# A change to a kernel

A Trainium2 kernel in raw Bass. Each change is traced through the code before it is run; then its result is given, and at the end why.

## The inputs

From the reference program:

~~~python
kernel_name = 'mk_decoder_postln_d2_seqx_r4_07ccd0'
~~~

The reference program's inputs, by name, type and shape:

~~~text
x: float32 [16, 128, 256]
ctx_1024: float32 [16, 128, 256]
mask_Bx1x1xS2_if1: int32 [16, 1, 1, 128]
L0_attn_c_attn_w: float32 [768, 256]
L0_attn_c_attn_b: float32 [768]
L0_attn_q2l_w: float32 [32, 16]
L0_attn_q2l_b: float32 [32]
L0_attn_kv2l_w: float32 [32, 16]
L0_attn_kv2l_b: float32 [32]
L0_attn_l2o_w: float32 [16, 32]
L0_attn_l2o_b: float32 [16]
L0_attn_wqk_w: float32 [32, 32]
L0_attn_wqk_b: float32 [32]
L0_attn_cproj_w: float32 [256, 256]
L0_attn_cproj_b: float32 [256]
L0_xattn_Wq: float32 [256, 256]
L0_xattn_bq: float32 [256]
L0_xattn_Wk: float32 [256, 256]
L0_xattn_bk: float32 [256]
L0_xattn_Wv: float32 [256, 256]
L0_xattn_bv: float32 [256]
L0_xattn_ln_gamma: float32 [256]
L0_xattn_ln_beta: float32 [256]
L0_ffn_w_gate: float32 [704, 256]
L0_ffn_w_up: float32 [704, 256]
L0_ffn_w_down: float32 [256, 704]
L1_attn_w_attn: float32 [512, 256]
L1_attn_b_attn: float32 [512]
L1_attn_w_k2: float32 [256, 256]
L1_attn_b_k2: float32 [256]
L1_attn_w_proj: float32 [256, 256]
L1_attn_b_proj: float32 [256]
L1_xattn_Wq: float32 [256, 256]
L1_xattn_bq: float32 [256]
L1_xattn_Wk: float32 [256, 256]
L1_xattn_bk: float32 [256]
L1_xattn_Wv: float32 [256, 256]
L1_xattn_bv: float32 [256]
L1_xattn_Wo: float32 [256, 256]
L1_xattn_bo: float32 [256]
L1_xattn_W1: float32 [256, 1024]
L1_xattn_b1: float32 [1024]
L1_xattn_W2: float32 [1024, 256]
L1_xattn_b2: float32 [256]
L1_xattn_g1: float32 [256]
L1_xattn_be1: float32 [256]
L1_xattn_g2: float32 [256]
L1_xattn_be2: float32 [256]
L1_ffn_weight: float32 [256, 256]
L1_ffn_bias: float32 [256]
~~~

## The kernel

This version passes the check below. Parts that the changes do not touch are left out, as marked.

~~~python
from contextlib import ExitStack
import concourse.bass as bass
from concourse import mybir
P = 128
TILES, D, HEADS, HD, LAT = 16, 256, 16, 16, 32
FFN, HID = 704, 1024
KD = D // P
GROUP = 4
ITERS = TILES // GROUP
HALF = FFN // 2
FK = (FFN + P - 1) // P
GU_TILES = 2 * FFN // P
# ... lines 13 to 20 left out
BELOW = 1.0 - 2.0 ** -22
FP4 = dict(block=16, top=6.0, least=1e-12, magic=1.5 * 2.0 ** 22, shrink=BELOW)
FP6 = dict(block=32, top=7.5, least=1e-30, magic=1.5 * 2.0 ** 20, shrink=1.0)
SCALES = {"l0": LAT ** -0.5, "l1": HD ** -0.5, "x1": HD ** -0.5}
COLS = dict(latb=8, qb=2, kb=2, vb=2, l2ob=2, kv2lb=1, wqkb=1, x0qb=2, l1qb=2, l1kb=2, l1k2b=2,
            x1qb=2, x1kb=2, x1vb=2, b1=8, rowmask=2, halfmask=2)
ROWS = dict(x0kvb=512, gamma=256, beta=256, l1pb=256, bo=256, b2=256, g1=256, be1=256, g2=256,
# ... lines 28 to 49 stand in the diff
    "x0_turn_x": ["xt", "kv"], "x0_project": ["q", "m"], "x0_attend": ["o"],
    "f0_turn_x": ["xt"], "f0_up": S_BANKS, "f0_turn_h": ["t0", "t1"], "f0_down": ["o"],
    "l1_turn_x": ["xt"], "l1_project": ["qk2", "k"],
    "l1_ma": S_BANKS, "l1_ma_value": ["y"], "l1_ma_back": ["yb"],
    "x1_turn_x": ["xt", "k", "v"], "x1_project": ["q"],
    "x1_turn_h": ["xt"], "x1_up": ["h0", "h1"], "x1_down": ["o"],
    "f1_turn_x": ["xt"], "f1_out": ["o"],
# ... lines 57 to 59 left out
                        _l + "_back": ["yb"], _l + "_turn": ["yt"], _l + "_out": ["o"]})
SETUP_FILLS = (["p_lat0", "p_lat1", "p_lat2", "p_lat3", "p_g", "p_latb", "p_v", "p_vb", "p_cb", "p_bo"]
               + [f"p_gu{n}" for n in range((GU_TILES + 1) // 2)] + [f"p_dn{n}" for n in range(4)] + ["p_f"])
SCORES = ["l0_scores", "l1_scores", "x1_scores"]
BACKS = ["l0_back", "l1_back", "x1_back"]
NORMS = ["l0_out", "x0_attend", "x0_affine", "f0_down", "l1_out", "x1_out", "x1_down", "x1_affine2", "f1_out"]
# ... lines 66 to 73 stand in the diff
    if turn == ITERS:
        return [(stage, t // GROUP, t % GROUP) for slot, stage, t in TIMELINE if slot >= TURN * ITERS]
    return [(stage, t // GROUP, t % GROUP) for slot, stage, t in TIMELINE if slot // TURN == turn]
def plan_banks():
    used, where, ring = [0] * 8, {}, {}
    for n, key in enumerate(SETUP_FILLS):
        where[key] = (4 + n % 4, used[4 + n % 4])
        used[4 + n % 4] += 1
    for stage, _, b in steps_in(1):
# ... lines 83 to 85 left out
    for _, stage, t in TIMELINE:
        for name in STAGE_FILLS.get(stage, []):
            k = S_BANKS.index(name) if name in S_BANKS else ring[stage, t % GROUP, name]
# ... lines 89 to 92 left out
def of_turn(i, b, value):
    if isinstance(i, int):
        return value(i * GROUP + b)
    reg, off = i
    found = [value((turn + off) * GROUP + b) for turn in range(1, ITERS)]
# ... lines 98 to 100 left out
def at(i, stages, stage, b, n=1, j=0):
    seq = [(s, t) for _, s, t in TIMELINE if s in stages]
    return of_turn(i, b, lambda t: seq.index((stage, t)) * n + j + 1)
def decoder_kernel(nc, x, xT, ctxT, mask, cols, rows, const, bconst, c_attn, blocks, wqk, cproj,
                   x0_w, gate_up, down, l1_w, x1_w, w1, w2, fw, out):
    with ExitStack() as ctx:
        def sb(name, shape, dt=F32):
            return ctx.enter_context(nc.sbuf_tensor(name, shape, dt))
        def sem(name):
            return ctx.enter_context(nc.semaphore(name))
        bank = [ctx.enter_context(nc.psum_tensor(f"bank{k}", [P, 512], F32)) for k in range(8)]
        full = [sem(f"bank{k}_full") for k in range(8)]
        empty = [sem(f"bank{k}_empty") for k in range(8)]
# ... lines 114 to 119 left out
        w_gu = sb("w_gu", [P, KD, 2 * FFN])
# ... lines 121 to 126 left out
        colt = sb("colt", [P, sum(COLS.values())])
        rowt = sb("rowt", [P, sum(ROWS.values())])
        cst = sb("cst", [P, sum(CONST.values())])
# ... lines 130 to 134 left out
        def cut(tile, parts):
            found, start = {}, 0
            for name, n in parts.items():
# ... lines 138 to 144 left out
        x_ = sb("x_", [P, GROUP, D])
        xb_ = sb("xb_", [P, GROUP, D])
        xt_ = sb("xt_", [P, GROUP, KD, P])
        y_ = sb("y_", [P, GROUP, D])
        ct_ = sb("ct_", [P, GROUP, KD, P])
        q_ = sb("q_", [P, GROUP, 4, P])
        k_ = sb("k_", [P, GROUP, 4, P])
        v_ = sb("v_", [P, GROUP, HEADS, 32])
        next_ = sb("next_", [P, GROUP, D])
# ... lines 154 to 159 left out
        scratch = sb("scratch", [P, 2, 3 * FFN + FK * P])
# ... lines 161 to 165 left out
        peak = sb("peak", [P, GROUP, HEADS])
        inv_sum = sb("inv_sum", [P, GROUP, HEADS])
        stats = sb("stats", [P, GROUP, 6])
        mean_var = sb("mean_var", [P, GROUP, 2])
        var_eps = sb("var_eps", [P, GROUP])
        rstd = sb("rstd", [P, GROUP])
# ... lines 172 to 184 left out
        def hid(b): return sc(b, 0, FFN)
        def tnh(b): return sc(b, FFN, FFN)
        def lev(b): return sc(b, 2 * FFN, FFN)
        def hT(b): return sc(b, 3 * FFN, FK * P)
        def xlev(b): return q_[:, b, 0:2, :].rearrange("p c t -> p (c t)")
        def xpow(b): return q_[:, b, 2:4, :].rearrange("p c t -> p (c t)")
        def xqu(b): return k_[:, b, 0:2, :].rearrange("p c t -> p (c t)")
# ... lines 192 to 207 left out
        dn_src = flat[:, GU_TILES * D:GU_TILES * D + 2 * FFN]
        wf_src = flat[:, GU_TILES * D + 2 * FFN:GU_TILES * D + 2 * FFN + 2 * D]
        prob_flat = prob[:, :, :].rearrange("p a n -> p (a n)")
# ... lines 211 to 213 left out
        came = {n: sem("came_" + n) for n in (
            "cols", "rows", "const", "bconst", "c_attn", "blocks", "wqk", "cproj", "x0_w", "gate_up", "down",
            "l1_w", "x1_w", "w1", "w2", "fw")}
        came_xT = [sem(f"came_xT{h}") for h in range(2)]
        came_x = [sem(f"came_x{b}") for b in range(GROUP)]
        came_ctx = [sem(f"came_ctx{b}") for b in range(GROUP)]
        came_mask = [sem(f"came_mask{h}") for h in range(2)]
        came_next = [sem(f"came_next{b}") for b in range(GROUP)]
        stored = [sem(f"stored{b}") for b in range(GROUP)]
        cleared, set_up, quant_w, tick = sem("cleared"), sem("set_up"), sem("quant_w"), sem("tick")
        x_biased = sem("x_biased")
        q_cos, q_sin, k_cos, k_swap, k_done = (sem(n) for n in ("q_cos", "q_sin", "k_cos", "k_swap", "k_done"))
# ... lines 226 to 232 stand in the diff
            if i is None:
                return WHERE[key][0], WHERE[key][1] + 1
            stage, b, name = key
            return WHERE[stage, b, name][0], of_turn(i, b, lambda t: WHERE[stage, t, name][1] + 1)
        def wait_full(eng, i, key):
            k, value = count(i, key)
# ... lines 239 to 243 left out
        def wait_empties(eng, i, keys):
            last = {WHERE[key][0]: key for key in sorted(keys, key=lambda key: WHERE[key][1])}
            for key in last.values():
# ... lines 247 to 260 left out
        def came_by(i, first, each):
            return of_turn(i, 0, lambda t: 16 * (t // GROUP * each + first))
        def before(i, b, n):
            if b >= n:
                return i, b - n
            return (i - 1 if isinstance(i, int) else (i[0], i[1] - 1)), b + GROUP - n
        block = ctx.enter_context(nc.Block())
        @block.sync
        def _(sp):
# ... lines 270 to 282 left out
            load("down", dn_src.rearrange("p (a n) -> p a n", n=FFN), by_rows(down))
# ... lines 284 to 288 left out
            for b in range(GROUP):
# ... lines 290 to 302 left out
            def there(i, b, ahead):
                return not isinstance(i, int) or i * GROUP + b + ahead < TILES
            def l0_project(i, b):
                if there(i, b, 2):
                    wait_full(sp, i, ("l0_project", b, "v"))
                    held()
                    sp.dma_start(xtin[:, b % 2, :, :], xT_v[:, :, rows_of(i, b, 2)]).then_inc(came_xT[b % 2], 16)
            def l1_turn_x(i, b):
                sp.wait_ge(x_new, at(i, NEW_X, "f0_norm", b))
                held()
                sp.wait_ge(x_biased, at(i, BIASED, "l0_rope", b))
                held()
                sp.dma_start(next_[0:P - 1, b, :], x_[1:P, b, :]).then_inc(came_next[b], 16)
            def x1_turn_x(i, b):
                if there(i, b, 2):
                    sp.wait_ge(masked, at(i, ["x1_turn_x"], "x1_turn_x", b))
# ... lines 319 to 323 left out
            def x1_scores(i, b):
                if there(i, b, GROUP):
                    wait_full(sp, i, ("x1_turn_x", b, "v"))
                    held()
                    sp.dma_start(ct_[:, b, :, :], ctx_v[:, :, rows_of(i, b, GROUP)]).then_inc(came_ctx[b], 16)
                    sp.wait_ge(e_done, at(i, ["l1_back"], "l1_back", b))
                    held()
                    sp.dma_start(next_[:, b, :], x[rows_of(i, b, GROUP), :]).then_inc(came_x[b], 16)
            def f1_norm(i, b):
                sp.wait_ge(x_new, at(i, NEW_X, "f1_norm", b))
                held()
                sp.dma_start(out[rows_of(i, b, 0), :], x_[:, b, :]).then_inc(stored[b], 16)
            table = {"l0_project": l0_project, "l1_turn_x": l1_turn_x, "x1_turn_x": x1_turn_x,
                     "x1_scores": x1_scores, "f1_norm": f1_norm}
            for b in range(GROUP):
                sp.sem_inc(stored[b], 16)
            run(sp, table, last=ITERS - 1)
            for b in range(GROUP):
                sp.wait_ge(stored[b], 16 * ITERS + 16)
        @block.gpsimd
        def _(pool):
# ... lines 345 to 353 left out
            def bias(stage, term, source, wait):
                def f(i, b):
                    wait(i, b)
                    pool.tensor_tensor(xb_[:, b, :], source(b), term, ALU.add).then_inc(x_biased, 1)
                return f
            def x_after(norm):
                return lambda i, b: pool.wait_ge(x_new, at(i, NEW_X, norm, b))
# ... lines 361 to 369 left out
            def l0_rope(i, b):
                pool.wait_ge(came_x[b], came_by(i, 1, 1))
                pool.tensor_tensor(xb_[:, b, :], next_[:, b, :], cproj_bias, ALU.add).then_inc(x_biased, 1)
                wait_empty(pool, i, ("l0_project", b, "ql"))
                pool.tensor_tensor(rows4(qs(b)), rows4(ql(b)), wide(con["sin_q"], 4), ALU.mult).then_inc(q_sin, 1)
                wait_empty(pool, i, ("l0_project", b, "kl"))
# ... lines 376 to 382 stand in the diff
                                       long(q_scale[:, b % 2, at0:at0 + nb], block), ALU.mult)\
                        .then_inc(dequant, 1)
                return f
            def affine2(i, b):
                bias("x1_affine2", row["be2"], lambda b: x_[:, b, :],
                     lambda i, b: wait_empty(pool, i, ("x1_down", b, "o")))(i, b)
                root("x1_affine2")(i, b)
            table = {s: root(s) for s in NORMS}
            table.update({
                "l0_rope": l0_rope, "x1_affine2": affine2,
                "x0_project": bias("x0_project", row["beta"], lambda b: x_[:, b, :], x_after("l0_norm")),
                "l1_project": bias("l1_project", proj_bias, lambda b: x_[:, b, :], x_after("f0_norm")),
                "x1_project": bias("x1_project", wo_bias, lambda b: x_[:, b, :], x_after("l1_norm")),
# ... lines 396 to 404 stand in the diff
        def _(act):
            def copy(i, key, dst, part=None):
                src = wait_full(act, i, key)[:, :] if part is None else part(wait_full(act, i, key))
                emptied(act.activation(dst, src, ACT.Copy), key)
            for j in range(2):
                copy(None, f"p_lat{j}", w_qlat[:, :, j * D:(j + 1) * D], lambda t: rows2(t[:, :]))
# ... lines 411 to 420 left out
            copy(None, "p_dn3", w_dn[0:FFN - 5 * P, 5, :], lambda t: t[0:FFN - 5 * P, 0:D])
# ... lines 422 to 425 left out
            def l0_project(i, b):
                for name, dst, off in (("ql", ql(b), 0), ("kl", kl(b), 4)):
                    if b >= 2 and name == "kl":
                        act.wait_ge(k_done, at(i, ["l0_rope"], "l0_rope", b - 2))
                    src = wait_full(act, i, ("l0_project", b, name))
# ... lines 431 to 433 left out
                    emptied(ins, ("l0_project", b, name))
                copy(i, ("l0_project", b, "v"), v_[:, b, :, 0:HD],
                     lambda t: t[:, 0:D].rearrange("p (h d) -> p h d", h=HEADS))
            def l0_latent(i, b):
                src = wait_full(act, i, ("l0_latent", b, "q"))
                emptied(act.activation(q_[:, b, :, :], rows4(src[:, :]), ACT.Identity, bias=col["wqkb"]),
                        ("l0_latent", b, "q"))
# ... lines 441 to 464 left out
            def f0_up(i, b):
                for j in range(2):
                    src = wait_full(act, i, ("f0_up", b, S_BANKS[j]))
                    act.activation(tnh(b)[:, j * HALF:(j + 1) * HALF], src[:, 0:HALF], ACT.Tanh, scale=0.5)\
                        .then_inc(tanhed, 1)
            def f0_turn_h(i, b):
                copy(i, ("f0_turn_h", b, "t0"), hT(b)[:, 0:512])
                copy(i, ("f0_turn_h", b, "t1"), hT(b)[:, 512:768], lambda t: t[:, 0:256])
            def l1_turn_x(i, b):
                turn("l1_turn_x", "xt")(i, b)
                act.wait_ge(x_new, at(i, NEW_X, "f0_norm", b))
                act.activation(v_[:, b, :, 0:HD], x_[:, b, :].rearrange("p (h d) -> p h d", h=HEADS), ACT.Copy)\
                    .then_inc(v_copied, 1)
            def l1_project(i, b):
                key = ("l1_project", b, "qk2")
# ... lines 480 to 483 left out
                wait_full(act, i, ("l1_project", b, "k"))
# ... lines 485 to 488 left out
            def x1_turn_x(i, b):
                turn("x1_turn_x", "xt")(i, b)
                copy(i, ("x1_turn_x", b, "v"), v_[:, b, :, 0:HD],
                     lambda t: t[:, 0:D].rearrange("p (h d) -> p h d", h=HEADS))
            def x1_up(i, b):
                src = wait_full(act, i, ("x1_up", b, "h0"))
# ... lines 495 to 497 left out
                emptied(ins, ("x1_up", b, "h0"))
            table = {
                "l0_project": l0_project, "l0_latent": l0_latent,
                "l0_scores": exps("l0"), "l1_scores": exps("l1"), "x1_scores": exps("x1"),
                "l0_mix": mix("l0"), "l1_mix": mix("l1"), "x1_mix": mix("x1"),
                "l0_value": value("l0_value", yt_), "l1_value": value("l1_value", yt_),
                "x1_value": value("x1_value", yt_), "l1_ma_value": value("l1_ma_value", ymt_),
                "l0_turn": turn("l0_turn", "yt"), "l1_turn": turn("l1_turn", "yt"), "x1_turn": turn("x1_turn", "yt"),
                "x0_turn_x": turn("x0_turn_x", "xt"), "f0_turn_x": turn("f0_turn_x", "xt"),
                "f1_turn_x": turn("f1_turn_x", "xt"), "x1_turn_h": turn("x1_turn_h", "xt"),
                "x0_project": q_out("x0_project", lambda b, m: x0q(b)[:, m * P:(m + 1) * P], col["x0qb"]),
                "x1_project": q_out("x1_project", lambda b, m: q_[:, b, m, :], col["x1qb"]),
                "f0_up": f0_up, "f0_turn_h": f0_turn_h, "l1_turn_x": l1_turn_x, "l1_project": l1_project,
                "x1_turn_x": x1_turn_x, "x1_up": x1_up,
            }
            run(act, table)
        @block.vector
        def _(dve):
# ... lines 516 to 538 left out
            step("v_bias", dve.memset(q_inv[:, :, :], 0.0))
            for j in range(2):
                step(f"v_wide{j}", dve.tensor_scalar(v_wide[:, j, :], ones, v_bias[:, j:j + 1], None, ALU.mult))
            src = wait_full(dve, None, "p_cb")
            emptied(dve.tensor_tensor(cproj_bias, src[:, 0:D], row["cpb"], ALU.add), "p_cb")
            step("cproj_bias", dve.memset(peak[:, :, :], 0.0))
# ... lines 545 to 551 stand in the diff
                    return ap.rearrange("p (a k) -> p a k", k=block)
                link(dve.tensor_reduce(top, blocked(src), AX_X, ALU.max, apply_absolute_value=True))
                link(dve.tensor_scalar(scale, top, 1.0 / kind["top"], kind["least"], ALU.mult, ALU.max))
# ... lines 555 to 560 stand in the diff
                link(dve.tensor_tensor(to, to, power, ALU.subtract))
            linked = [0]
            def link_w(ins):
                linked[0] += 1
                ins.then_inc(quant_w, 1)
                dve.wait_ge(quant_w, linked[0])
            pieces = [(gu_src[:, s * D:min(s + 4, GU_TILES) * D], FP4, "gate_up") for s in range(0, GU_TILES, 4)]
            pieces += [(dn_src[:, a * FFN:(a + 1) * FFN], FP4, "down") for a in range(2)]
            pieces += [(wf_src, FP6, "fw")]
# ... lines 570 to 576 stand in the diff
            def moments(i, stage, b):
                dve.bn_stats(stats[:, b, :], y_[:, b, :]).then_inc(parted, 1)
                dve.wait_ge(parted, at(i, NORMS, stage, b))
                dve.sem_inc(tick, 1)
                dve.bn_aggr(mean_var[:, b, :], stats[:, b, :]).then_inc(varied, 1)
            def residual(stage, other):
                def f(i, b):
                    key = (stage, b, "o")
                    src = wait_full(dve, i, key)
                    if other is xb_:
                        name = {"l0_out": "l0_rope", "l1_out": "l1_project", "x1_out": "x1_project",
                                "x1_down": "x1_turn_h", "f1_out": "f1_turn_x"}[stage]
                        dve.wait_ge(x_biased, at(i, BIASED, name, b))
                    emptied(dve.tensor_tensor(y_[:, b, :], src[:, 0:D], other[:, b, :], ALU.add), key)
                    wait_empty(dve, i, key)
                    moments(i, stage, b)
                return f
            def norm(stage, of):
                def f(i, b):
                    dve.wait_ge(rooted, at(i, NORMS, of, b))
                    if stage == "l0_norm":
                        dve.wait_ge(stored[b], came_by(i, 1, 1))
                    if stage == "f1_norm":
                        pass
                    dve.tensor_scalar(x_[:, b, :], y_[:, b, :], mean_var[:, b, 0:1], rstd[:, b:b + 1],
                                      ALU.subtract, ALU.mult).then_inc(x_new, 1)
                return f
            def affine_norm(stage, of, gain, plus, biased):
                def f(i, b):
# ... lines 606 to 613 left out
                    if stage != "x1_affine1":
# ... lines 615 to 617 left out
            def l0_rope(i, b):
                wait_empty(dve, i, ("l0_project", b, "ql"))
                dve.tensor_tensor(rows4(qc(b)), rows4(ql(b)), wide(con["cos"], 4), ALU.mult).then_inc(q_cos, 1)
                wait_empty(dve, i, ("l0_project", b, "kl"))
                dve.sem_inc(tick, 1)
                dve.stream_shuffle(kw(b), kl(b), [n ^ 1 for n in range(32)]).then_inc(k_swap, 1)
                dve.wait_ge(k_swap, at(i, ["l0_rope"], "l0_rope", b, 2, 0))
                dve.tensor_tensor(rows4(kw(b)), rows4(kw(b)), wide(con["sin_k"], 4), ALU.mult).then_inc(k_swap, 1)
                dve.wait_ge(k_swap, at(i, ["l0_rope"], "l0_rope", b, 2, 1))
                dve.wait_ge(k_cos, at(i, ["l0_rope"], "l0_rope", b))
# ... lines 628 to 668 left out
                return f
            def x0_turn_x(i, b):
                key = ("x0_turn_x", b, "kv")
                src = wait_full(dve, i, key)
                emptied(dve.tensor_tensor(x0kv(b), src[:, :], row["x0kvb"], ALU.add), key)
            def x0_project(i, b):
# ... lines 675 to 690 stand in the diff
                    part = slice(j * HALF, (j + 1) * HALF)
                    emptied(dve.scalar_tensor_tensor(out=hid(b)[:, part], in0=tnh(b)[:, part], scalar=1.0,
                                                     in1=bank[j][:, 0:HALF], op0=ALU.add, op1=ALU.mult),
                            ("f0_up", b, S_BANKS[j]))
                for j in range(2):
                    wait_empty(dve, i, ("f0_up", b, S_BANKS[j]))
                    part = slice(j * HALF, (j + 1) * HALF)
                    src = wait_full(dve, i, ("f0_up", b, S_BANKS[2 + j]))
# ... lines 699 to 707 stand in the diff
                for m in range(KD):
                    for e in range(2):
                        ins = dve.tensor_scalar(k_[:, b, 2 * e + m, :], src[:, m * P:(m + 1) * P],
                                                col["l1kb"][:, m:m + 1], col["rowmask"][:, e:e + 1],
                                                ALU.add, ALU.mult)
                emptied(ins, key)
                wait_empty(dve, i, ("l1_project", b, "qk2"))
                dve.scalar_tensor_tensor(out=qa(b), in0=q_[:, b, 0:2, :], scalar=0.02,
                                         in1=q_[:, b, 0:2, :], op0=ALU.mult, op1=ALU.min).then_inc(qa_done, 1)
            def l1_ma(i, b):
                for r in range(4):
                    src = wait_full(dve, i, ("l1_ma", b, S_BANKS[r]))
                    emptied(dve.tensor_tensor(rows4(ma_[:, r, :]), rows4(src[:, :]), wide(con["below"], 4),
                                              ALU.mult), ("l1_ma", b, S_BANKS[r]))
            def l1_ma_back(i, b):
                key = ("l1_ma_back", b, "yb")
# ... lines 724 to 726 left out
            def x1_turn_x(i, b):
# ... lines 728 to 734 left out
                dve.wait_ge(masked, at(i, ["x1_turn_x"], "x1_turn_x", b))
                key = ("x1_turn_x", b, "k")
# ... lines 737 to 742 left out
                emptied(ins, key)
            def x1_up(i, b):
                src = wait_full(dve, i, ("x1_up", b, "h1"))
                for c in range(4):
                    ins = dve.tensor_scalar(ff(b, 4 + c), src[:, c * P:(c + 1) * P],
                                            col["b1"][:, 4 + c:5 + c], 0.0, ALU.add, ALU.max)
# ... lines 749 to 755 stand in the diff
                "l0_back": back("l0"), "l1_back": back("l1"), "x1_back": back("x1"),
                "l0_out": residual("l0_out", xb_), "l0_norm": norm("l0_norm", "l0_out"),
                "x0_turn_x": x0_turn_x, "x0_project": x0_project, "x0_attend": residual("x0_attend", x_),
# ... lines 759 to 765 stand in the diff
                "x1_turn_x": x1_turn_x, "x1_out": residual("x1_out", xb_),
                "x1_affine1": affine_norm("x1_affine1", "x1_out", row["g1"], lambda b: row["be1"], None),
                "x1_up": x1_up, "x1_down": residual("x1_down", xb_),
# ... lines 769 to 775 stand in the diff
        def _(pe):
            def free(i, key):
                if i is None:
                    k, n = WHERE[key]
                else:
                    stage, b, name = key
# ... lines 782 to 791 left out
            for part, name in enumerate(("q", "k")):
# ... lines 793 to 804 left out
            for part, name in enumerate(("q", "k")):
# ... lines 806 to 823 left out
            pe.wait_ge(came["x1_w"], 16)
            for key, lhs, w in (("p_cb", v_wide, w_cproj[:, :, :]), ("p_bo", x1v_wide, w_x1[:, :, 3 * D:4 * D])):
                dst = free(None, key)
                for k in range(KD):
                    ins = mm(dst[:, 0:D], lhs[:, k, :], w[:, k, :], k == 0, k == 1)
                filled(ins, key)
# ... lines 830 to 843 stand in the diff
                    size = min(P, FFN - c * P)
                    for a in range(2):
# ... lines 846 to 852 stand in the diff
                    ins = pe.transpose(dst[:, (2 * k + a) * P:(2 * k + a + 1) * P],
                                       wf_src[:, a * D + k * P:a * D + (k + 1) * P], ident)
            filled(ins, "p_f")
            for n in ("wqk", "bconst"):
                pe.wait_ge(came[n], 16)
            for n, k in (("p_v", 0), ("p_dn3", 0), ("p_f", 0)):
# ... lines 859 to 876 left out
            def l0_project(i, b):
                pe.wait_ge(came_xT[b % 2], came_by(i, b // 2 + 1, 2))
                xin = xtin[:, b % 2, :, :]
                dst = free(i, ("l0_project", b, "ql"))
                filled(features(dst, w_qlat, 0, 4, xin), ("l0_project", b, "ql"))
                dst = free(i, ("l0_project", b, "kl"))
                filled(features(dst, w_klat, 0, 4, xin), ("l0_project", b, "kl"))
                dst = free(i, ("l0_project", b, "v"))
                filled(tokens(dst, xin, w_v0, 0, D), ("l0_project", b, "v"))
            def l0_latent(i, b):
                key = ("l0_latent", b, "q")
                pe.wait_ge(q_cos, at(i, ["l0_rope"], "l0_rope", b))
                pe.wait_ge(q_sin, at(i, ["l0_rope"], "l0_rope", b))
# ... lines 890 to 892 left out
            def scores(layer):
                stage = layer + "_scores"
                def f(i, b):
                    if layer == "l0":
                        pe.wait_ge(k_done, at(i, ["l0_rope"], "l0_rope", b))
                        wait_empty(pe, i, ("l0_latent", b, "q"))
                    elif layer == "l1":
                        wait_empties(pe, i, [("l1_project", b, "qk2"), ("l1_project", b, "k")])
                    else:
                        wait_empties(pe, i, [("x1_project", b, "q"), ("x1_turn_x", b, "k")])
# ... lines 903 to 921 left out
            def weigh(dst, values, weights):
                for c in range(4):
                    for r in range(4):
                        ins = mm(dst[32 * r:32 * r + 32, c * P:(c + 1) * P], values[:, 4 * c + r, :],
                                 weights[:, r, c * P:(c + 1) * P])
                return ins
            def value(layer):
                def f(i, b):
                    key = (layer + "_value", b, "y")
                    keys = [(layer + "_mix", b, f"t{r}") for r in range(4)]
                    if layer == "l1":
                        pe.wait_ge(v_copied, at(i, ["l1_turn_x"], "l1_turn_x", b))
                    else:
                        keys.append(("l0_project" if layer == "l0" else "x1_turn_x", b, "v"))
# ... lines 936 to 944 left out
            def turn(layer):
                last = "l1_ma_back" if layer == "l1" else layer + "_back"
# ... lines 947 to 957 left out
            def turn_x(i, stage, norm, b):
                pe.wait_ge(x_new, at(i, NEW_X, norm, b))
                turn_tile(i, (stage, b, "xt"), x_[:, b, :])
            def x0_turn_x(i, b):
                if isinstance(i, int) and i + b == 0:
                    pe.wait_ge(came["x0_w"], 16)
                turn_x(i, "x0_turn_x", "l0_norm", b)
                pe.wait_ge(came_ctx[b], came_by(i, 1, 1))
                dst = free(i, ("x0_turn_x", b, "kv"))
                filled(tokens(dst, ct_[:, b, :, :], w_x0, D, 2 * D), ("x0_turn_x", b, "kv"))
            def x0_project(i, b):
                wait_empty(pe, i, ("x0_turn_x", b, "xt"))
                dst = free(i, ("x0_project", b, "q"))
                filled(features(dst, w_x0, 0, KD, xt_[:, b, :, :]), ("x0_project", b, "q"))
                wait_empty(pe, i, ("x0_turn_x", b, "kv"))
                dst = free(i, ("x0_project", b, "m"))
# ... lines 974 to 976 left out
                filled(ins, ("x0_project", b, "m"))
            def x0_attend(i, b):
                key = ("x0_attend", b, "o")
                wait_empties(pe, i, [("x0_project", b, "q"), ("x0_project", b, "m")])
# ... lines 981 to 984 left out
            def turn_quant(stage, quantized):
                def f(i, b):
                    pe.wait_ge(dequant, at(i, QUANTS, quantized, b))
                    turn_tile(i, (stage, b, "xt"), xqu(b))
                return f
            def f0_up(i, b):
                wait_empty(pe, i, ("f0_turn_x", b, "xt"))
                for j in range(4):
                    key = ("f0_up", b, S_BANKS[j])
# ... lines 994 to 1000 stand in the diff
                pe.transpose(dst[:, 0:P], hid(b)[:, 4 * P:5 * P], ident)
                filled(pe.transpose(dst[0:FFN - 5 * P, P:2 * P], hid(b)[:, 5 * P:FFN], ident), key)
            def f0_down(i, b):
                key = ("f0_down", b, "o")
                wait_empties(pe, i, [("f0_turn_h", b, "t0"), ("f0_turn_h", b, "t1")])
                dst = free(i, key)
                for c in range(FK):
                    size = min(P, FFN - c * P)
# ... lines 1009 to 1011 left out
            def l1_turn_x(i, b):
                if isinstance(i, int) and i + b == 0:
                    pe.wait_ge(came["l1_w"], 16)
                turn_x(i, "l1_turn_x", "f0_norm", b)
            def l1_project(i, b):
                wait_empty(pe, i, ("l1_turn_x", b, "xt"))
                dst = free(i, ("l1_project", b, "qk2"))
                filled(features(dst, w_l1, 0, 4, xt_[:, b, :, :]), ("l1_project", b, "qk2"))
                dst = free(i, ("l1_project", b, "k"))
                filled(features(dst, w_l1, 2 * D, KD, xt_[:, b, :, :]), ("l1_project", b, "k"))
            def l1_ma(i, b):
                pe.wait_ge(qa_done, at(i, ["l1_project"], "l1_project", b))
                pe.wait_ge(ka_done, at(i, ["l1_back"], "l1_back", b))
                for r in range(4):
                    free(i, ("l1_ma", b, S_BANKS[r]))
                for c in range(4):
                    for r in range(4):
                        ins = mm(bank[r][:, c * P:(c + 1) * P], ka_[32 * r:32 * r + 32, b % 2, 2 * (c % 2) + c // 2, :],
                                 q_[32 * r:32 * r + 32, b, 2 + c // 2, :])
                        if c == 3:
                            filled(ins, ("l1_ma", b, S_BANKS[r]))
            def l1_ma_value(i, b):
                key = ("l1_ma_value", b, "y")
                pe.wait_ge(e_done, at(i, ["l1_back"], "l1_back", b))
                for r in range(4):
                    wait_empty(pe, i, ("l1_ma", b, S_BANKS[r]))
                dst = free(i, key)
                filled(weigh(dst, e_[:, b % 2, :, :], ma_), key)
            def l1_ma_back(i, b):
                wait_empty(pe, i, ("l1_ma_value", b, "y"))
                turn_tile(i, ("l1_ma_back", b, "yb"), ymt_, 4)
            def x1_turn_x(i, b):
                turn_x(i, "x1_turn_x", "l1_norm", b)
                dst = free(i, ("x1_turn_x", b, "k"))
                filled(features(dst, w_x1, D, KD, ct_[:, b, :, :]), ("x1_turn_x", b, "k"))
                dst = free(i, ("x1_turn_x", b, "v"))
                filled(tokens(dst, ct_[:, b, :, :], w_x1, 2 * D, D), ("x1_turn_x", b, "v"))
            def x1_project(i, b):
                wait_empty(pe, i, ("x1_turn_x", b, "xt"))
                dst = free(i, ("x1_project", b, "q"))
                filled(features(dst, w_x1, 0, KD, xt_[:, b, :, :]), ("x1_project", b, "q"))
            def x1_turn_h(i, b):
                pe.wait_ge(affine, at(i, AFFINES, "x1_affine1", b, 2, 1))
                turn_tile(i, ("x1_turn_h", b, "xt"), y_[:, b, :])
            def x1_up(i, b):
# ... lines 1057 to 1059 left out
                wait_empty(pe, i, ("x1_turn_h", b, "xt"))
                for j in range(2):
                    dst = free(i, ("x1_up", b, f"h{j}"))
                    filled(features(dst, w_1, j * 512, 4, xt_[:, b, :, :]), ("x1_up", b, f"h{j}"))
            def x1_down(i, b):
                key = ("x1_down", b, "o")
                wait_empties(pe, i, [("x1_up", b, "h0"), ("x1_up", b, "h1")])
# ... lines 1067 to 1070 left out
            table = {
                "l0_project": l0_project, "l0_latent": l0_latent,
                "l0_scores": scores("l0"), "l1_scores": scores("l1"), "x1_scores": scores("x1"),
                "l0_mix": mix("l0"), "l1_mix": mix("l1"), "x1_mix": mix("x1"),
                "l0_value": value("l0"), "l1_value": value("l1"), "x1_value": value("x1"),
                "l0_back": back("l0"), "l1_back": back("l1"), "x1_back": back("x1"),
                "l0_turn": turn("l0"), "l1_turn": turn("l1"), "x1_turn": turn("x1"),
                "l0_out": project_out("l0_out", ("l0_turn", "yt"), w_cproj, 0),
# ... lines 1079 to 1090 stand in the diff
def kernel(**inputs):
    import ml_dtypes
    import numpy as np
    import concourse.bacc as bacc
    from concourse.bass_utils import run_bass_kernel_spmd
    g = {k: np.asarray(v) for k, v in inputs.items()}
# ... lines 1097 to 1113 left out
    inv_freq = (f4(1.0) / np.power(f4(10000.0), np.arange(0, LAT, 2, dtype=f4) / f4(LAT))).astype(f4)
# ... lines 1115 to 1134 left out
    arrays = dict(
        x=g["x"].reshape(TILES * P, D), xT=g["x"].reshape(TILES * P, D).T,
        ctxT=g["ctx_1024"].reshape(TILES * P, D).T, mask=g["mask_Bx1x1xS2_if1"].reshape(TILES, P),
# ... lines 1138 to 1148 left out
    for name, a in arrays.items():
        a = np.ascontiguousarray(a)
        feeds[f"in_{name}"] = a
        args.append(nc.dram_tensor(f"in_{name}", a.shape, mybir.dt.from_np(a.dtype), kind="ExternalInput").ap())
    args.append(nc.dram_tensor("out_0", (TILES * P, D), F32, kind="ExternalOutput").ap())
    decoder_kernel(nc, *args)
    r = run_bass_kernel_spmd(nc, [feeds], core_ids=[0])
    return np.asarray(r.results[0]["out_0"]).reshape(TILES, P, D)
~~~

## The check

Each version is built for the chip and then run in the instruction-level simulator with its race detector on. The run must end, and the outputs must be finite and agree with the reference within bounds. A version can fail by a data race, a semaphore race, a deadlock, NaN or inf, wrong values, a read of memory that it has not written, or a refusal by the build. The simulator fills memory that was never written with NaN and refuses most reads of bytes that still belong to an earlier tile.

## Change 1, to the kernel above

~~~diff
--- before.py
+++ after.py
@@ -28,22 +28,20 @@
             be2=256, fb=256, cpb=256)
 CONST = dict(ident=128, cos=128, sin_k=128, sin_q=128, blocks=128, below=128, ones=128)
 BLOCKS = dict(q=256, k=256, kT=256, l2o=256)
-STAGES = ["l0_project", "l0_rope", "l0_latent",
-          "l0_scores", "l0_mix", "l0_value", "l0_back", "l0_turn", "l0_out", "l0_norm",
-          "x0_turn_x", "x0_project", "x0_attend", "x0_affine", "x0_norm",
-          "f0_quant", "f0_turn_x", "f0_up", "f0_gate", "f0_turn_h", "f0_down", "f0_norm",
-          "l1_turn_x", "l1_project",
-          "l1_scores", "l1_mix", "l1_value", "l1_back", "l1_ma", "l1_ma_value", "l1_ma_back",
-          "l1_turn", "l1_out", "l1_norm",
-          "x1_turn_x", "x1_project",
-          "x1_scores", "x1_mix", "x1_value", "x1_back", "x1_turn", "x1_out", "x1_affine1",
-          "x1_turn_h", "x1_up", "x1_down", "x1_affine2", "x1_norm",
-          "f1_quant", "f1_turn_x", "f1_out", "f1_norm"]
-START = (0, 13, 26, 39)
-TIMELINE = sorted(((len(STAGES) * (t // GROUP) + START[t % GROUP] + s, t) for t in range(TILES)
-                   for s in range(len(STAGES))))
-TIMELINE = [(slot, STAGES[slot - len(STAGES) * (t // GROUP) - START[t % GROUP]], t) for slot, t in TIMELINE]
-TURN = len(STAGES)
+STAGES = dict(
+    l0_project=0, l0_rope=1, l0_latent=1, l0_scores=1, l0_mix=1, l0_value=1, l0_back=1, l0_turn=1,
+    l0_out=1, l0_norm=1, x0_turn_x=1, x0_project=1, x0_attend=1, x0_affine=1, x0_norm=1,
+    f0_quant=1, f0_level=1, f0_turn_x=1, f0_up=1, f0_gate=0, h_quant=1, h_level=1, f0_turn_h=2, f0_down=1,
+    f0_norm=1, l1_turn_x=1, l1_project=1, l1_scores=1, l1_mix=1, l1_value=1, l1_back=1, l1_ma=1,
+    l1_ma_value=1, l1_ma_back=1, l1_turn=1, l1_out=1, l1_norm=1, x1_turn_x=1, x1_project=1,
+    x1_scores=1, x1_mix=1, x1_value=1, x1_back=1, x1_turn=1, x1_out=1, x1_affine1=1, x1_turn_h=1,
+    x1_up=1, x1_down=1, x1_affine2=1, x1_norm=1, f1_quant=1, f1_level=1, f1_turn_x=2, f1_out=1,
+    f1_norm=1)
+SLOT = {stage: sum(list(STAGES.values())[:n + 1]) for n, stage in enumerate(STAGES)}
+STEP = -(-(max(SLOT.values()) + 1) // GROUP)
+TURN = STEP * GROUP
+TIMELINE = [(slot, list(STAGES)[n], t) for slot, t, n in sorted(
+    (STEP * t + slot, t, n) for t in range(TILES) for n, slot in enumerate(SLOT.values()))]
 S_BANKS = ["s0", "s1", "s2", "s3"]
 STAGE_FILLS = {
     "l0_project": ["ql", "kl", "v"], "l0_latent": ["q"],
@@ -66,8 +64,10 @@
 NEW_X = ["l0_norm", "x0_norm", "f0_norm", "l1_norm", "x1_norm", "f1_norm"]
 AFFINES = ["x0_affine", "x1_affine1", "x1_affine2"]
 BIASED = ["l0_rope", "x0_project", "l1_project", "x1_project", "x1_turn_h", "x1_affine2", "f1_turn_x"]
-QUANTS = ["f0_quant", "f0_gate", "f1_quant"]
-QSTEPS = 9
+QUANTS = ["f0_level", "h_level", "f1_level"]
+QUANTED = ["f0_quant", "h_quant", "f1_quant"]
+QSTEPS = dict(scaled=5, levels=4)
+W_STEPS = 10
 SETUP_STEPS = ["k2_bias", "l1pb", "x1v_wide", "g_blk", "lat_bias", "v_bias", "v_wide0", "v_wide1",
                "cproj_bias", "wo_bias"]
 def steps_in(turn):
@@ -226,7 +226,7 @@
         peaked, exped, inverse = sem("peaked"), sem("exped"), sem("inverse")
         parted, varied, eps_in, rooted = sem("parted"), sem("varied"), sem("eps_in"), sem("rooted")
         x_new, affine = sem("x_new"), sem("affine")
-        quant, dequant = sem("quant"), sem("dequant")
+        scaling, quant, dequant = sem("scaling"), sem("quant"), sem("dequant")
         tanhed, v_copied, qa_done, ka_done = sem("tanhed"), sem("v_copied"), sem("qa_done"), sem("ka_done")
         e_done, masked = sem("e_done"), sem("masked")
         def count(i, key):
@@ -376,7 +376,7 @@
                 pool.tensor_tensor(k_[:, b, :, :], rows4(kl(b)), wide(con["cos"], 4), ALU.mult).then_inc(k_cos, 1)
             def dequantize(stage, to, lev, n, block, at0):
                 def f(i, b):
-                    pool.wait_ge(quant, at(i, QUANTS, stage, b, QSTEPS, QSTEPS - 1))
+                    pool.wait_ge(quant, at(i, QUANTS, stage, b, QSTEPS["levels"], QSTEPS["levels"] - 1))
                     nb = n // block
                     pool.tensor_tensor(to(b).rearrange("p (a k) -> p a k", k=block),
                                        lev(b).rearrange("p (a k) -> p a k", k=block),
@@ -396,9 +396,9 @@
                 "x1_turn_h": bias("x1_turn_h", row["b2"], lambda b: y_[:, b, :],
                                   lambda i, b: pool.wait_ge(affine, at(i, AFFINES, "x1_affine1", b, 2, 1))),
                 "f1_turn_x": bias("f1_turn_x", row["fb"], lambda b: x_[:, b, :], x_after("x1_norm")),
-                "f0_quant": dequantize("f0_quant", xqu, xlev, D, FP4["block"], 44),
-                "f0_gate": dequantize("f0_gate", hid, lev, FFN, FP4["block"], 0),
-                "f1_quant": dequantize("f1_quant", xqu, xlev, D, FP6["block"], 44),
+                "f0_level": dequantize("f0_level", xqu, xlev, D, FP4["block"], 44),
+                "h_level": dequantize("h_level", hid, lev, FFN, FP4["block"], 0),
+                "f1_level": dequantize("f1_level", xqu, xlev, D, FP6["block"], 44),
             })
             run(pool, table)
         @block.scalar
@@ -545,7 +545,7 @@
             src = wait_full(dve, None, "p_bo")
             emptied(dve.tensor_tensor(wo_bias, src[:, 0:D], row["bo"], ALU.add), "p_bo")
             step("wo_bias", dve.memset(inv_sum[:, :, :], 0.0))
-            def levels(src, to, power, n, kind, h, at0, link):
+            def scaled(src, to, n, kind, h, at0, link):
                 nb, block = n // kind["block"], kind["block"]
                 top, scale, inv = (t[:, h, at0:at0 + nb] for t in (q_top, q_scale, q_inv))
                 def blocked(ap):
@@ -555,6 +555,7 @@
                 link(dve.reciprocal(inv, scale))
                 link(dve.tensor_scalar(inv, inv, kind["shrink"], None, ALU.mult))
                 link(dve.tensor_tensor(blocked(to), blocked(src), long(inv, block), ALU.mult))
+            def levels(to, power, kind, link):
                 link(dve.tensor_scalar(power.bitcast(I32), to.bitcast(I32), EXPONENT, None, ALU.bitwise_and))
                 link(dve.tensor_scalar(power, power, 1.0, kind["magic"], ALU.max, ALU.mult))
                 link(dve.tensor_tensor(to, to, power, ALU.add))
@@ -570,7 +571,8 @@
             for src, kind, name in pieces:
                 n = src.shape[1]
                 dve.wait_ge(came[name], 16)
-                levels(src, prob_flat[:, 0:n], prob_flat[:, 1024:1024 + n], n, kind, 0, 0, link_w)
+                scaled(src, prob_flat[:, 0:n], n, kind, 0, 0, link_w)
+                levels(prob_flat[:, 0:n], prob_flat[:, 1024:1024 + n], kind, link_w)
                 link_w(dve.tensor_tensor(src.rearrange("p (a k) -> p a k", k=kind["block"]),
                                          prob_flat[:, 0:n].rearrange("p (a k) -> p a k", k=kind["block"]),
                                          long(q_scale[:, 0, 0:n // kind["block"]], kind["block"]), ALU.mult))
@@ -675,16 +677,20 @@
                 key = ("x0_project", b, "m")
                 src = wait_full(dve, i, key)
                 emptied(dve.tensor_tensor(rows2(x0m(b)), rows2(src[:, 0:D]), wide(con["blocks"], 2), ALU.mult), key)
-            def quantize(i, stage, b, src, to, power, n, kind, at0):
+            def links(i, group, signal, stage, b, n):
                 events = [0]
                 def link(ins):
-                    ins.then_inc(quant, 1)
-                    dve.wait_ge(quant, at(i, QUANTS, stage, b, QSTEPS, events[0]))
+                    ins.then_inc(signal, 1)
+                    dve.wait_ge(signal, at(i, group, stage, b, n, events[0]))
                     events[0] += 1
-                levels(src, to, power, n, kind, b % 2, at0, link)
+                return link
+            def scale_stage(i, stage, b, src, to, n, kind, at0):
+                scaled(src, to, n, kind, b % 2, at0, links(i, QUANTED, scaling, stage, b, QSTEPS["scaled"]))
+            def level_stage(stage, to, power, kind):
+                return lambda i, b: levels(to(b), power(b), kind, links(i, QUANTS, quant, stage, b, QSTEPS["levels"]))
             def f0_quant(i, b):
                 dve.wait_ge(x_new, at(i, NEW_X, "x0_norm", b))
-                quantize(i, "f0_quant", b, x_[:, b, :], xlev(b), xpow(b), D, FP4, 44)
+                scale_stage(i, "f0_quant", b, x_[:, b, :], xlev(b), D, FP4, 44)
             def f0_gate(i, b):
                 for j in range(2):
                     dve.wait_ge(tanhed, at(i, ["f0_up"], "f0_up", b, 2, j))
@@ -699,9 +705,10 @@
                     emptied(dve.scalar_tensor_tensor(out=hid(b)[:, part], in0=hid(b)[:, part], scalar=0.5,
                                                      in1=src[:, 0:HALF], op0=ALU.mult, op1=ALU.mult),
                             ("f0_up", b, S_BANKS[2 + j]))
+            def h_quant(i, b):
                 for j in range(2):
                     wait_empty(dve, i, ("f0_up", b, S_BANKS[2 + j]))
-                quantize(i, "f0_gate", b, hid(b), lev(b), tnh(b), FFN, FP4, 0)
+                scale_stage(i, "h_quant", b, hid(b), lev(b), FFN, FP4, 0)
             def l1_project(i, b):
                 key = ("l1_project", b, "k")
                 src = wait_full(dve, i, key)
@@ -749,7 +756,7 @@
                 emptied(ins, ("x1_up", b, "h1"))
             def f1_quant(i, b):
                 dve.wait_ge(x_new, at(i, NEW_X, "x1_norm", b))
-                quantize(i, "f1_quant", b, x_[:, b, :], xlev(b), xpow(b), D, FP6, 44)
+                scale_stage(i, "f1_quant", b, x_[:, b, :], xlev(b), D, FP6, 44)
             table = {
                 "l0_rope": l0_rope,
                 "l0_scores": softmax("l0"), "l1_scores": softmax("l1"), "x1_scores": softmax("x1"),
@@ -759,7 +766,8 @@
                 "x0_affine": affine_norm("x0_affine", "x0_attend", row["gamma"], lambda b: xb_[:, b, :],
                                          "x0_project"),
                 "x0_norm": norm("x0_norm", "x0_affine"),
-                "f0_quant": f0_quant, "f0_gate": f0_gate, "f0_down": residual("f0_down", x_),
+                "f0_quant": f0_quant, "f0_level": level_stage("f0_level", xlev, xpow, FP4), "f0_gate": f0_gate,
+                "h_quant": h_quant, "h_level": level_stage("h_level", lev, tnh, FP4), "f0_down": residual("f0_down", x_),
                 "f0_norm": norm("f0_norm", "f0_down"),
                 "l1_project": l1_project, "l1_ma": l1_ma, "l1_ma_back": l1_ma_back,
                 "l1_out": residual("l1_out", xb_), "l1_norm": norm("l1_norm", "l1_out"),
@@ -769,7 +777,8 @@
                 "x1_affine2": affine_norm("x1_affine2", "x1_down", row["g2"], lambda b: xb_[:, b, :],
                                           "x1_affine2"),
                 "x1_norm": norm("x1_norm", "x1_affine2"),
-                "f1_quant": f1_quant, "f1_out": residual("f1_out", xb_), "f1_norm": norm("f1_norm", "f1_out"),
+                "f1_quant": f1_quant, "f1_level": level_stage("f1_level", xlev, xpow, FP6),
+                "f1_out": residual("f1_out", xb_), "f1_norm": norm("f1_norm", "f1_out"),
             }
             run(dve, table)
         @block.tensor
@@ -830,14 +839,14 @@
             pe.wait_ge(came["const"], 16)
             for n in range((GU_TILES + 1) // 2):
                 m = min(2, GU_TILES - 2 * n)
-                pe.wait_ge(quant_w, (QSTEPS + 1) * (2 * n // 4 + 1))
+                pe.wait_ge(quant_w, W_STEPS * (2 * n // 4 + 1))
                 dst = free(None, f"p_gu{n}")
                 for k in range(KD):
                     for t in range(m):
                         src = gu_src[:, (2 * n + t) * D + k * P:(2 * n + t) * D + (k + 1) * P]
                         ins = pe.transpose(dst[:, (k * m + t) * P:(k * m + t + 1) * P], src, ident)
                 filled(ins, f"p_gu{n}")
-            pe.wait_ge(quant_w, (QSTEPS + 1) * 5)
+            pe.wait_ge(quant_w, W_STEPS * 5)
             for n, chunks in enumerate(((0, 1), (2, 3), (4,), (5,))):
                 dst = free(None, f"p_dn{n}")
                 for s, c in enumerate(chunks):
@@ -846,7 +855,7 @@
                         ins = pe.transpose(dst[0:size, (2 * s + a) * P:(2 * s + a + 1) * P],
                                            dn_src[:, a * FFN + c * P:a * FFN + c * P + size], ident)
                 filled(ins, f"p_dn{n}")
-            pe.wait_ge(quant_w, (QSTEPS + 1) * 6)
+            pe.wait_ge(quant_w, W_STEPS * 6)
             dst = free(None, "p_f")
             for k in range(KD):
                 for a in range(2):
@@ -994,7 +1003,7 @@
                     dst = free(i, key)
                     filled(tokens(dst, xt_[:, b, :, :], w_gu, j * HALF, HALF), key)
             def f0_turn_h(i, b):
-                pe.wait_ge(dequant, at(i, QUANTS, "f0_gate", b))
+                pe.wait_ge(dequant, at(i, QUANTS, "h_level", b))
                 turn_tile(i, ("f0_turn_h", b, "t0"), hid(b), 4)
                 key = ("f0_turn_h", b, "t1")
                 dst = free(i, key)
@@ -1079,12 +1088,12 @@
                 "l1_out": project_out("l1_out", ("l1_turn", "yt"), w_l1, 3 * D),
                 "x1_out": project_out("x1_out", ("x1_turn", "yt"), w_x1, 3 * D),
                 "x0_turn_x": x0_turn_x, "x0_project": x0_project, "x0_attend": x0_attend,
-                "f0_turn_x": turn_quant("f0_turn_x", "f0_quant"), "f0_up": f0_up, "f0_turn_h": f0_turn_h,
+                "f0_turn_x": turn_quant("f0_turn_x", "f0_level"), "f0_up": f0_up, "f0_turn_h": f0_turn_h,
                 "f0_down": f0_down, "l1_turn_x": l1_turn_x, "l1_project": l1_project,
                 "l1_ma": l1_ma, "l1_ma_value": l1_ma_value, "l1_ma_back": l1_ma_back,
                 "x1_turn_x": x1_turn_x, "x1_project": x1_project, "x1_turn_h": x1_turn_h,
                 "x1_up": x1_up, "x1_down": x1_down,
-                "f1_turn_x": turn_quant("f1_turn_x", "f1_quant"),
+                "f1_turn_x": turn_quant("f1_turn_x", "f1_level"),
                 "f1_out": project_out("f1_out", ("f1_turn_x", "xt"), w_f, 0),
             }
             run(pe, table)
~~~

### Trace

1. The diff, in order.
 - `STAGES` becomes a dict of slot increments, with `SLOT`, `STEP`, `TURN` and `TIMELINE` rebuilt.
 - The groups become `QUANTS` (level stages) and `QUANTED` (scale stages). `QSTEPS` is a dict, and `W_STEPS = 10`.
 - Semaphore `scaling` is added.
 - Pool `dequantize` waits on `QSTEPS["levels"]`, and its table keys are renamed.
 - `levels` is cut into `scaled` and `levels`, and the setup loop calls both.
 - `quantize` becomes `links`, `scale_stage` and `level_stage`. `f0_gate` is cut, its tail going to `h_quant`.
 - The DVE and PE tables, the `quant_w` waits and the `dequant` waits are renamed to match.

2. Slots. The running sums give:
 - l0_project 0, l0_scores 3, l0_value 5, l0_back 6, l0_norm 9
 - x0_turn_x 10, x0_norm 14
 - f0_quant 15, f0_level 16, f0_turn_x 17, f0_up 18, f0_gate 18, h_quant 19, h_level 20, f0_turn_h 22, f0_down 23, f0_norm 24
 - l1_scores 27, l1_back 30, l1_ma 31, l1_ma_back 33, l1_turn 34, l1_norm 36
 - x1_scores 39, x1_turn 43, x1_down 48
 - f1_quant 51, f1_level 52, f1_turn_x 54, f1_norm 56

 `STEP` = ceil(57/4) = 15 and `TURN` = 60. The old values were 13 and 52.

3. Does the sort keep the two stages of slot 18 in order? The key is `(STEP * t + slot, t, n)`. f0_up has the smaller n, so it comes first, and both precede anything of tile t+1 in that slot. `list(STAGES)[n]` recovers the right name.

4. Does the register loop still see linear counts? Tile 4k+b fills slots 60k+15b to 60k+15b+56. Turns 1, 2 and 3 therefore hold the same steps, taken from groups k and k-1. For an entry at slot s >= 60, the same entry one turn later lies at s+60 >= 120. Tiles 0 to 3 end by 45+56 = 101, so each further turn adds a constant number of earlier entries, and `at` is linear from turn 1.

5. Could an offset of -2 now reach a negative tile? Stages with offset -1 are s >= 45 for b=1, s >= 30 for b=2 and s >= 15 for b=3; b=0 has none. Formerly the thresholds were old indices 39, 26 and 13, that is x1_back, l1_value and x0_affine. The new sets start at x1_affine1, l1_back and f0_quant, so no old stage gains an offset of -1. No printed line calls `before`.

6. Link counts. `scaled` links the reduce, scale, reciprocal, shrink and multiply: 5, matching `scaled=5`. `levels` links the AND, the max/mult, the add and the subtract: 4, matching `levels=4`. In setup 5+4+1 = 10 = `W_STEPS`. PE waits of 10·(2n//4+1), 50 and 60 match four gate_up pieces (11 tiles in steps of four is three; GU_TILES must be checked).

7. Checking that: `GU_TILES` = 2·704/128 = 11. The pieces start at s = 0, 4, 8, so there are three, plus two for down and one for fw: six in all. Fill n=5 waits for 10·(10//4+1) = 30. Down waits for 50 and fw for 60. These agree, and step 6's "four" was wrong.

8. Run-time links. In `scaling`, f0_quant of tile 0 waits for 1 to 5 and h_quant of tile 0 for 6 to 10. The DVE is the only incrementer, and it waits after each increment. `quant` goes the same way in fours: f0_level of tile 0 waits for 1 to 4. Pool waits for `events` index 3, which is value 4. Once it passes, the earlier `scaling` links were already waited out by the DVE, so `q_scale` and lev are complete. The PE waits on `dequant` under "f0_level", "h_level" and "f1_level", which are the names in both `QUANTS` and the Pool table.

9. The cut in `f0_gate`. The waits for s2 and s3 empty now stand at the head of `h_quant`. Between them the DVE runs l0_scores of tile t+1, which refills s0 to s3. Does the later wait still mean the right event? `count` gives the fill's own number. The later fill's empty follows a PE `free`, which itself follows this empty, so >= N is met in order. The hid bytes are then read only after both writes. The s0/s1 waits stay beside the in-place reread, so the read-after-write on the DVE, which the Trainium skill's VectorE page says its pipeline drain does not cover, is waited for.

10. S-bank deadlock? f0_up of t and l0_scores of t+1 share residue 3. PE fills s0 to s3 for f0_up, ACT does its tanh, and DVE `f0_gate` empties all four before its own l0_scores step. On PE the scores fills come after f0_up. Each engine meets the same order, so no cycle forms. l1_ma (residue 1), x1_scores (9) and l1_scores (12) are filled and drained within their stages.

11. q_scale, q_top and q_inv, halved by b % 2. FFN uses columns 0..43 and D uses 44 up. Tile t+2 runs f0_level at relative slot 46, where Pool reads columns 44 up. Tile t overwrites them in f1_quant at 51. Is Pool's read ordered first? `dequant` leads to PE f0_turn_x (47), then ACT, PE f0_up, `tanhed`, and DVE f0_gate (48), before 51. In the other direction, Pool's read for t at 52 reaches the DVE through f1_out at 55, and the next writer is t+4 at 75. Columns 0..43 are next written by t+2 at 49, after t's f0_down residual at 23.

12. Data held across the new gap. lev, hid and tnh lie in `scratch[b % 2]` over slots 18 to 23. The next same-parity f0_up is at 48. xlev and xpow are q_[b] and xqu is k_[b], per tile of the group. At 15 to 17 and 51 to 54 no printed stage of the same tile touches them otherwise. k_[b] is rewritten by Pool l0_rope of t+4 at 61, after waiting on l0_project empty. That follows PE l0_project, queued behind the f1_turn_x transposes, and PE matmuls complete in program order.

13. Single shared attention buffers. Scores/mix/value/back fall at residues 3/4/5/6, 12/13/14/0 and 9/10/11/12. l1_ma to ma_back take 1/2/3. No second scores enters between a scores and its mix, nor a second value between a value and its back. At residue 12, x1_back of the older tile precedes l1_scores. `ma_` and `ymt_` serve one tile at a time.

14. Group-wide reuse. SP loads next_[b] at x1_scores (39), and l0_rope of t+4 uses it at 61. ct_ is loaded at 39 and used at 70. The store at 56 precedes l0_norm at 69, which waits `stored[b]`. xb_ is read at 55 and rewritten at 61, behind `wait_empty` only for later operands. Is that first Pool write ordered after the DVE read of f1_out? Pool's own root for f1_out waits on the DVE's statistics, which follow that add, and it sits earlier in Pool's queue. The root body is left out, but its role is shown by `rooted`.

15. Operands. Every instruction is carried over with the same engine and memory. No tensor grows and only one semaphore is added. The body of `run` and the ring rule are left out.

16. Weighing. No fault follows from the printed lines. The riskiest new access is the read of hid in `h_quant` after an interleaved refill of the same banks; the moved `wait_empty(dve, i, ("f0_up", b, S_BANKS[2 + j]))` closes it. The remaining risk is a hidden wait or buffer alias tied to the old spacing. The forecast is a pass.

Verdict before the run: it passes the check (chance of passing: 82 in 100).

### Result

The version passed the check.

## Why change 1 passed

A near version deadlocked:

~~~text
DeadlockException: Deadlock detected!
simulate(): machine quiescent with 74 timeline(s) still parked — deadlock:
  core 0 I-1188: parked on SemWait { wait: SyncWait { sync_type: semaphore, id: 108, ant_name: Some("bank0_empty"), wait_mode: sem_ge_imm, wait_value: Some(3), wait_reg: None }, receive_overhead_ns: 8 }
  core 0 I-2498: parked on SemWait { wait: SyncWait { sync_type: semaphore, id: 100, ant_name: Some("bank0_full"), wait_mode: sem_ge_imm, wait_value: Some(3), wait_reg: None }, receive_overhead_ns: 7 }
[cut]
~~~

From that version to this one:

~~~diff
--- before.py
+++ after.py
@@ -32,5 +32,5 @@
     l0_project=0, l0_rope=1, l0_latent=1, l0_scores=1, l0_mix=1, l0_value=1, l0_back=1, l0_turn=1,
     l0_out=1, l0_norm=1, x0_turn_x=1, x0_project=1, x0_attend=1, x0_affine=1, x0_norm=1,
-    f0_quant=1, f0_level=1, f0_turn_x=1, f0_up=1, f0_gate=1, h_quant=1, h_level=1, f0_turn_h=2, f0_down=1,
+    f0_quant=1, f0_level=1, f0_turn_x=1, f0_up=1, f0_gate=0, h_quant=1, h_level=1, f0_turn_h=2, f0_down=1,
     f0_norm=1, l1_turn_x=1, l1_project=1, l1_scores=1, l1_mix=1, l1_value=1, l1_back=1, l1_ma=1,
     l1_ma_value=1, l1_ma_back=1, l1_turn=1, l1_out=1, l1_norm=1, x1_turn_x=1, x1_project=1,
@@ -41,6 +41,6 @@
 STEP = -(-(max(SLOT.values()) + 1) // GROUP)
 TURN = STEP * GROUP
-TIMELINE = [(slot, stage, t) for slot, t, stage in sorted((STEP * t + slot, t, stage)
-                                                          for t in range(TILES) for stage, slot in SLOT.items())]
+TIMELINE = [(slot, list(STAGES)[n], t) for slot, t, n in sorted(
+    (STEP * t + slot, t, n) for t in range(TILES) for n, slot in enumerate(SLOT.values()))]
 S_BANKS = ["s0", "s1", "s2", "s3"]
 STAGE_FILLS = {
~~~

The place most likely to break is the bank reuse between two tiles. With `STEP` = 15, `f0_up` of tile t and `l0_scores` of tile t+1 share slot 18, relative to t, and both use banks s0 to s3. The PE fills them for `f0_up`, and its `l0_scores` needs them emptied. Only the DVE's `f0_gate` does that.

`f0_gate=0` keeps the gate in slot 18, and the sort on `(STEP * t + slot, t, n)` puts tile t before t+1. The DVE queue therefore has the gate ahead of the softmax.

The near version has `f0_gate=1`. The gate moves to slot 19, while `STEP` stays 15 because ceil(58/4) = 15. The DVE then meets `l0_scores` of t+1 first and waits for banks that the PE cannot fill until the gate behind that wait has run.

The message fits. The `STAGE_FILLS` entry of `l0_scores` is left out; if it fills `S_BANKS`, as step 10 takes it, bank 0 is filled first by `l0_scores` of tile 0, `f0_up` of tile 0 and `l0_scores` of tile 1, so `bank0_full` >= 3 is likely the DVE's wait. `bank0_empty` >= 3 is likely ACT in the same stage waiting for the same fill to be emptied. The message names no stage. The rule comes from the code: in-order queues with crossed waits.

The sort by `n` looks inert for this fault, since `f0_up` and `f0_gate` stand in different engines' tables (not run alone).

On a chip. No chip run of this version is shown, and a pass in the simulator leaves that open.

The trace in hindsight. The forecast was right. Step 10 decided it: "DVE `f0_gate` empties all four before its own l0_scores step" is what the near version lacks.

One step is false. Step 6 says "four gate_up pieces"; range(0, 11, 4) gives three, as step 7 corrects.

Step 16 calls the `hid` read in `h_quant` the riskiest access; the evidence points to the queue order of step 10.

Step 14 rests on a left-out root body. Step 12 rests on left-out occupants of `scratch`. The pass settles these doubts for the simulator only.

To carry over. When a software-pipelined schedule of in-order engine queues is respaced, find each pair of tiles that shares PSUM banks in one slot. Check that the stage emptying the first fill precedes, on its own engine, the stage that waits for the second.
